# A change to a kernel

A Trainium2 kernel in raw Bass. Each change is traced through the code before it is run; then its result is given, and at the end why.

## The kernel

This version passes the check below. Parts that the changes do not touch are left out, as marked.

~~~python
from contextlib import ExitStack
import numpy as np
import concourse.bass as bass
from concourse import mybir
F32 = mybir.dt.float32
BF16 = mybir.dt.bfloat16
F32R = mybir.dt.float32r
U32 = mybir.dt.uint32
ACT = mybir.ActivationFunctionType
ALU = mybir.AluOpType
AXIS_X = mybir.AxisListType.X
P = 128
N_HEAD = 16
PAGE = 32
ROPE_THETA = 10000.0
TOPK = 2
LN_EPS = 1e-5
RMS_EPS = 1e-8
TOPK_EPS = 1e-6
GATE_MAX = 2.0 ** 100
HALF = 64
PARTS = 3
RUNS = [(0, 0, 3), (0, 1, 2), (0, 2, 1)]
MASK_BIG = -1.0e38
class Engine:
    def __init__(self, engine):
        self.engine, self.past = engine, {}
    def wait_ge(self, sem, value):
        if value > self.past.get(sem.name, 0):
            self.past[sem.name] = value
            self.engine.wait_ge(sem, value)
def due(starts, step, offset=0):
    return [b for b, first in starts.items() if first + offset == step]
def build(nc, x, xT_in, wq2, w_downT, wkv_up, wo, norm_weight, router_wT, sw1, sw2, sb2, b1T_in,
          ew1, ew2, eb2, rope_cos, rope_sin, stack_rows, ident_in, ident_bf_in,
          margin_in, prior_in, region_in, thresholds_in, upto_in, tile_index_in, token_in, place_in, out):
    B, T, E = x.shape
    L = w_downT.shape[0]
    D = E // N_HEAD
    NE, _, H = ew1.shape
    assert E == P and D == 8 and T == 512
    QT = T // P
    NT = B * QT
    HT = H // P
    NP = N_HEAD // 2
    GH = 4
    NG = N_HEAD // GH
    PPB = P // PAGE
    N_MASK = QT * (PPB - 1)
    ROWS_CONST = PARTS + N_MASK
    ROW_TERM = PARTS
    ROW_MASK = ROW_TERM + D * sum(n for _, _, n in RUNS)
    PIECES = 2 * len(RUNS)
    DEPTH = ROW_MASK + N_MASK
    assert DEPTH <= HALF
    SCALE = 1.0 / float(np.sqrt(D))
    VW = 32
    PAIR = 2 * D
    SLOTS = 10
    LAG = 34
    NSTACK = 3
    FT = 2 * P
    ROWS = NT * P + FT
    N_TILES = NT * P * TOPK // FT + NE - 1
    MAX_E_TILES = NT * P // FT
    N_FULL = -(-((B - 2) * T * TOPK - NE * (FT - 1)) // FT)
    NBUF = 4
    NPROB = 14
    N_SHARED = NT // 2
    ROW_W = E + 4
    GROUPS = B * NG
    PER_B = NG * SLOTS
    PER_H = PER_B // 2
    END = GROUPS * SLOTS + LAG
    PROJECT = {(b, s): PER_B * b + (-52, -39)[s] for b in range(B) for s in range(2)}
    PROJECT[1, 1] = PROJECT[1, 0] + 6
    LOADS = {(b, s): PROJECT[b, s] + 13 for b in range(B) for s in range(2)}
    MAXIMA = {(b, half): PER_B * b + PER_H * (half + 1) for b in range(B) for half in range(2)}
    VALUES = {b: PER_B * b + 14 for b in range(B)}
    BASE = {b: LAG + PER_B * (b + 1) for b in range(B)}
    NAMES = ("heads0", "heads1", "attnT", "wo", "stats0", "stats1", "aggr", "norm", "xn", "token", "xnT", "low",
             "router", "gate", "lead", "above", "order", "chosen", "share", "total", "rank",
             "scaled", "row", "rows", "scatter")
    OFFSETS = dict.fromkeys(range(B - 3), (10, 11, 15, 18, 20, 21, 22, 26, 34, 39, 41, 44, 48,
# ... lines 85 to 93 left out
    LATE = (B - 2, B - 1)
    FINISH = {(name, b): BASE[b] + at for b in range(B) for name, at in zip(NAMES, OFFSETS[b], strict=True)}
    SCATTER = {(b, n): FINISH["scatter", b] + (2 * n + 4 * (b == B - 4 and n >= QT) if b < B - 3 else 2 * n // 3 if b == B - 1 else n)
               for b in range(B) for n in range(TOPK * QT)}
    SPLIT = {e: END + e // 2 for e in range(NE)}
    SPLIT_SHARED = END - PER_B
    CUM_FULL = FINISH["row", B - 3]
    PLAN_FULL, PLAN = END, FINISH["rows", B - 1] + 1
    units = [("shared", m) for m in range(4)]
    for u in range(N_FULL):
        units += [("routed", u)] + ([("shared", 4), ("shared", 5)] if u == N_FULL - 1 else [])
    N_EARLY = len(units)
    first_late = len([unit for unit in units if unit[0] == "shared"])
    units += [("routed", u) for u in range(N_FULL, N_TILES)]
    units += [("shared", m) for m in range(first_late, N_SHARED)]
    place_of = {unit: n for n, unit in enumerate(units)}
    N_UNITS = len(units)
    assert N_UNITS == N_SHARED + N_TILES
    SUMS = END + place_of["routed", N_TILES - 1] + 5
    FINAL = {}
    for b in range(B):
        n = place_of["shared", 2 * b + 1]
        FINAL[b] = max(SUMS + b, END + n + 2 if n >= N_EARLY else 0)
    BIAS = {b: END + N_EARLY + 2 + 2 * b for b in range(B)}
    FIRST, LAST = PROJECT[0, 0], FINAL[B - 1] + 2
    def unit_at(n):
        return units[n] if 0 <= n < N_UNITS else (None, None)
    def finishing(name, step):
        return [b for b in range(B) if FINISH[name, b] == step]
    def scores_at(step):
        return (*divmod(step - LAG, SLOTS), *divmod(step, SLOTS))
    def max_key(n):
        return "max", n - n % 2
    def heads_key(b, c):
        return ("heads", b, c) if FINISH["heads0", b] >= END else ("heads", b)
    ring_a, ring_d, tail = {}, {}, {}
    for step in range(FIRST, LAST):
        X, sx, M, s = scores_at(step)
        to_act = [("exp", X * SLOTS + sx + i) for i in range(2)] if 0 <= X < GROUPS and sx % 2 == 0 else []
        to_dve = [max_key(M * SLOTS + s)] if 0 <= M < GROUPS and s % 2 == 0 else []
        to_act += [("maxima", b, half) for b, half in due(MAXIMA, step, 6)]
        to_act += [("values", b) for b in due(VALUES, step)]
        to_act += [("fold", 0)] if step == FIRST else []
        for b, s in due(PROJECT, step):
            to_dve += [("project", b, s)]
        for c in range(2):
# ... lines 140 to 152 left out
    RING_A = len([key for key in ring_a if key not in tail])
    RING_D = len([key for key in ring_d if key not in tail])
    tail_keys = list(tail)
    pooled = {("setup", n): n for n in range(5)}
    for step in range(FIRST, LAST):
# ... lines 158 to 171 left out
    with ctx:
        def sb(name, shape, dt=F32, side="left"):
            return ctx.enter_context(nc.sbuf_tensor(name, shape, dt, side=side))
        def sem(name):
            return ctx.enter_context(nc.semaphore(name))
        psum = ctx.enter_context(nc.psum_tensor("psum", [P, 8, 512], F32))
        A_BANKS, D_PAIRS, PV_BANK, TURN_BANK, TAIL_BANK = (0, 1, 2), (3, 5), 7, 6, 7
        x_tok = sb("x_tok", [P, NT, E])
# ... lines 180 to 202 left out
        W = H + HT * E
        Q_WORDS = K_WORDS = NP * T // 2
        S_WORDS = Q_WORDS + K_WORDS
        recycled = sb("recycled", [P, max(2 * S_WORDS, (NE + 1) * W)])
        w_sb = recycled[:, 0:(NE + 1) * W].rearrange("p (f w) -> p f w", w=W)
        FIRST_FFNS = S_WORDS // W
# ... lines 209 to 231 left out
        def asb(name, shape, dt=F32):
            return att.enter_context(nc.sbuf_tensor(name, shape, dt))
# ... lines 234 to 242 left out
        V_BLOCK = GH * VW + PAIR
# ... lines 244 to 279 left out
        f_stats = sb("f_stats", [P, 2, QT, 6])
        f_moments = sb("f_moments", [P, NT, 2])
        f_rstd = sb("f_rstd", [P, NT])
        f_shift = sb("f_shift", [P, NT])
        y_pair = recycled[:, W:W + B * TOPK * QT * E].rearrange("p (b k q e) -> p b k q e", b=B, k=TOPK, q=QT)
        scr_qk = nc.dram_tensor("scr_qk", [B, 2, PARTS * P, T], BF16, kind="Internal").ap()
        xs_dram = nc.dram_tensor("xs_dram", [NE * ROWS + FT, ROW_W], F32, kind="Internal").ap()
        ys_dram = nc.dram_tensor("ys_dram", [TOPK * NT * P + NBUF * FT, E], F32, kind="Internal").ap()
        scr_m = nc.dram_tensor("scr_m", [B, 2, PARTS * N_HEAD // 2, T], BF16, kind="Internal").ap()
# ... lines 289 to 304 left out
        s_norm, s_mom, s_xn = (sem(n) for n in ("norm", "mom", "xn"))
        s_route, s_rows, s_place = sem("route"), sem("rows"), sem("place")
        s_scatter = [sem(f"scatter{i}") for i in range(2)]
        s_whi, s_wlo, s_whi0, s_wlo0 = (sem(n) for n in ("w_hi", "w_lo", "w_shared_hi", "w_shared_lo"))
        s_plan, s_table = sem("plan"), sem("table")
        s_regend, s_pad, s_padtile, s_token = sem("region_end"), sem("pad"), sem("pad_tile"), sem("token")
        s_spill = sem("spill")
        s_xs = [sem(f"xs_in{i}") for i in range(NBUF)]
        s_ys = [sem(f"ys_out{i}") for i in range(NBUF)]
        s_turn, s_xhi, s_xlo, s_w1, s_w2 = (sem(n) for n in ("x_turned", "x_hi", "x_lo", "w1", "w2"))
        s_hid, s_g, s_o, s_y = sem("hid"), sem("g"), sem("o"), sem("y")
        s_meta, s_ready = sem("y_meta"), sem("y_ready")
        s_bias, s_ysum, s_comb = sem("bias"), sem("y_sum"), sem("combined")
        s_yin = [sem(f"y_in{b}") for b in range(B)]
        s_fvar, s_frstd, s_final, s_out = sem("f_var"), sem("f_rstd"), sem("final"), sem("out")
        pe, act, dve, pool, sp = (Engine(e) for e in (nc.tensor, nc.scalar, nc.vector, nc.gpsimd, nc.sync))
        N_LATE = 16 * 12
        N_ROWS = 16 * 6
        def pool_did(*key):
            return s_pool, pooled[key] + 1
        def bank_of(*key):
            if key in tail:
                return psum[:, TAIL_BANK, :]
            if key in ring_a:
                return psum[:, A_BANKS[ring_a[key] % len(A_BANKS)], :]
            return pair_of_banks(*key)[:, 0, :]
        def pair_of_banks(*key):
            first = D_PAIRS[ring_d[key] % len(D_PAIRS)]
            return psum[:, first:first + 2, :]
        def full(*key):
            return (s_a_full, ring_a[key] + 1) if key in ring_a else (s_d_full, ring_d[key] + 1)
        def done(*key):
            return (s_a_done, ring_a[key] + 1) if key in ring_a else (s_d_done, ring_d[key] + 1)
        def bank_free(*key):
            if key in tail:
                k = tail[key]
                return done(*tail_keys[k - 1]) if k else (s_outT, 2 * B)
            if key in ring_a:
                return s_a_done, ring_a[key] - len(A_BANKS) + 1
            return s_d_done, ring_d[key] - len(D_PAIRS) + 1
        def xn_did(b):
            return (s_xn, 6 * (b - LATE[0]) + 5) if b in LATE else pool_did("xn", b)
        def xn_lo_did(b):
            return (s_xn, 6 * (b - LATE[0]) + 6) if b in LATE else pool_did("xn_lo", b)
        def load_of(b):
            return 16 * 2 * (PIECES + 1) * (b // NSTACK + 1) - (32 if b % NSTACK == 0 else 0)
        def maxima_of(b, half):
            return 32 * (2 * (b // NSTACK) + half + 1)
        def probs_at(G, s):
            return (G * SLOTS + s) % NPROB
        def pv_of_slot(G, s):
            return 4 * G + 1 + (0 if s < GH else 2 if s < 2 * GH else 3)
        def exp_plan(g, s):
            if s < GH:
                return [(g * GH + (s ^ 1), 0, 0)]
            if s < 2 * GH:
                return [(g * GH + (s - GH ^ 1), 1, 0), (g * GH + (s - GH ^ 1), 3, 3 * P)]
            return [(g * GH + (2 * GH + 1 - s) + 2 * i, 2, 2 * P * i) for i in range(2)]
        def max_plan(g, s):
            if s < GH:
                return [(g * GH + s, 3, 0)]
            if s < 2 * GH:
                return [(g * GH + s - GH, 2, 0), (g * GH + s - GH, 0, 3 * P)]
            return [(g * GH + (s - 2 * GH) + 2 * i, 1, 2 * P * i) for i in range(2)]
        tiles_of = lambda b: slice(b * QT, (b + 1) * QT)
        pair_of = lambda m: slice(2 * m, 2 * m + 2)
        rows_of = lambda dram, first: dram[bass.ds(first, FT), :].rearrange("(p j) e -> p j e", p=P)
        def memory_of_attention(engine):
            engine.wait_ge(s_pv, 4 * GROUPS)
            engine.wait_ge(s_mneg, 5 * 2 * B)
            engine.wait_ge(*done("maxima", B - 1, 1))
            engine.wait_ge(*pool_did("low", B - 1, 1))
            for half in range(2):
                engine.wait_ge(s_mst[half], 16 * B)
            for s_ in range(2):
                engine.wait_ge(s_store[s_], 16 * B)
        def slot(s, c):
            return PARTS - 1 - c if s else c
        def stack_piece(b, s, n, pairs=slice(0, NP)):
            n, hp = divmod(n, 2)
            first = RUNS[n][s]
            i, r = b % NSTACK, HALF * hp + ROW_TERM + D * sum(run[2] for run in RUNS[:n])
            src = scr_qk[b, s].rearrange("(r h j) t -> h r j t", h=2, j=NP)[hp]
            return ((q_stack, k_stack)[s][i][r:r + D * RUNS[n][2], pairs, :].rearrange("d j t -> d (j t)"),
                    src[D * first:D * (first + RUNS[n][2]), pairs, :].rearrange("d j t -> d (j t)"))
        def first_stack(dma, s):
            for half in range(2):
                for n in range(PIECES):
                    dma(*stack_piece(0, s, n, slice(half * NP // 2, (half + 1) * NP // 2))
                        ).then_inc(s_stack[0] if half else s_half, 16)
        def sync_program():
            dma = nc.sync.dma_start
            def load_xT(b):
                dma(xT[b % NSTACK][:, :], xT_in[b]).then_inc(s_xT[b % NSTACK], 16)
            def place_rows(i):
                bf = lambda s, first, n: (stack_rows[s, first:first + n, :].bitcast(BF16).unsqueeze(1)
                                          .broadcast_to([n, NP, T]))
                for hp in range(2):
                    r = HALF * hp
                    dma(k_stack[i][r:r + PARTS, :, :], bf(1, 0, PARTS)).then_inc(s_rows_in[i], 16)
                    dma(k_stack[i][r + ROW_MASK:r + DEPTH, :, :], bf(1, PARTS, N_MASK)).then_inc(s_rows_in[i], 16)
                    dma(q_stack[i][r + ROW_MASK:r + DEPTH, :, :], bf(0, PARTS, N_MASK)).then_inc(s_rows_in[i], 16)
            def zero_rows(b):
                i = b % NSTACK
                if b >= NSTACK:
                    sp.wait_ge(*full("exp", PER_B * (b - NSTACK + 1) - 1))
                for hp in range(2):
                    dma(q_stack[i][HALF * hp:HALF * hp + PARTS, :, :],
                        stack_rows[0, 0:PARTS, :].bitcast(BF16).unsqueeze(1).broadcast_to([PARTS, NP, T])
                        ).then_inc(s_stack[i] if b else s_half, 16)
            def load_weights(ffns, landed):
                for f in ffns:
                    w1, w2 = (sw1, sw2) if f == 0 else (ew1[f - 1], ew2[f - 1])
                    dma(w_sb[:, f, 0:H], w1).then_inc(landed, 16)
                    dma(w_sb[:, f, H:W].rearrange("p (t o) -> p t o", o=E),
                        w2.rearrange("(t p) o -> p t o", p=P)).then_inc(landed, 16)
            def load_tile(u):
                full_only = u < N_FULL
                sp.wait_ge(s_table, 1 if full_only else 2)
                row = nc.sync.value_load(table[0:1, 1, u:u + 1], min_val=0, max_val=NE * ROWS)
                if not full_only:
                    sp.wait_ge(s_pad, 16 * (NE + 1))
                for i in range(2):
                    sp.wait_ge(s_scatter[i], 16 * TOPK * QT * (B // 2 - (1 if full_only else 0)))
                if u >= NBUF:
                    sp.wait_ge(s_turn, u - NBUF + 1)
                    sp.wait_ge(s_meta, 5 * (u - NBUF + 1))
                dma(x_in[u % NBUF][:, :, :], rows_of(xs_dram, row)).then_inc(s_xs[u % NBUF], 16)
            late = [(wo_sb[:, :], wo), (nw_col[:, :], norm_weight.rearrange("(p a) -> p a", a=1)),
# ... lines 434 to 448 left out
            for step in range(FIRST, LAST):
                for b, half in due(MAXIMA, step, 7):
                    sp.wait_ge(*done("maxima", b, half))
                    dma(scr_m[b, half], mT[half][:, :]).then_inc(s_mst[half], 16)
                    sp.wait_ge(s_mst[half], 16 * (b + 1))
                    sp.wait_ge(*done(*max_key(PER_B * b + PER_H * (half + 1) - 1)))
                    for hp in range(2):
                        dma(q_stack[b % NSTACK][HALF * hp:HALF * hp + PARTS, 4 * half:4 * half + 4, :],
                            scr_m[b, half].rearrange("(c j h) t -> h c j t", c=PARTS, h=2)[hp]
                            ).then_inc(s_mld[b % NSTACK], 16)
                for b, s in due(PROJECT, step, 11):
                    if (b, s) != (0, 1):
                        sp.wait_ge(*pool_did("low", b, s))
                        dma(scr_qk[b, s].rearrange("(c p) t -> p c t", c=PARTS), parts[s][:, :, :]).then_inc(s_store[s], 16)
                for n in range(PIECES):
                    for b, s in due(LOADS, step, n):
                        if (b, s) != (0, 1):
                            if n == 0:
                                if s == 0 and b > 0:
                                    zero_rows(b)
                                sp.wait_ge(s_store[s], 16 * (b + 1))
                            if b:
                                dma(*stack_piece(b, s, n)).then_inc(s_stack[b % NSTACK], 16)
                            elif n == 0:
                                first_stack(dma, s)
                for b in due(VALUES, step, 2):
                    if b + NSTACK < B:
                        sp.wait_ge(*full("values", b))
                        load_xT(b + NSTACK)
                if step == LOADS[1, 0] + PIECES:
# ... lines 479 to 490 left out
                for n, f in enumerate([0, *range(1, FIRST_FFNS), *range(2 * FIRST_FFNS, NE + 1)]):
                    if step == LAG + PER_B * (B - 2) + 4 * n:
                        sp.wait_ge(*full("exp", PER_B * (B - 2) - 1))
                        load_weights([f], s_weights if f else s_w_shared)
                for n, f in enumerate(range(FIRST_FFNS, 2 * FIRST_FFNS)):
                    if step == LAG + PER_B * (B - 1) + 4 * n:
                        sp.wait_ge(*full("exp", PER_B * (B - 1) - 1))
                        load_weights([f], s_weights)
                if step == END:
                    memory_of_attention(sp)
                    for u in range(NBUF):
                        load_tile(u)
                    dma(b2_rows[:, 0, :], sb2.rearrange("(a n) -> a n", a=1).broadcast_to([P, E])).then_inc(s_b2, 16)
                    dma(b2_rows[:, 1:, :], eb2.unsqueeze(0).broadcast_to([P, NE, E])).then_inc(s_b2, 16)
                if step == PLAN:
                    sp.wait_ge(s_padtile, 1)
                    dma(rows_of(xs_dram, NE * ROWS), pad[:, :, :]).then_inc(s_pad, 16)
                    sp.wait_ge(s_regend, 1)
                    for e_ in range(NE):
                        first = nc.sync.value_load(region_end[0:1, e_:e_ + 1], min_val=0, max_val=NE * ROWS - FT)
                        dma(rows_of(xs_dram, first), pad[:, :, :]).then_inc(s_pad, 16)
                kind, u = unit_at(step - END)
                if kind == "routed" and u + NBUF < N_TILES:
                    load_tile(u + NBUF)
            for r in range(NBUF):
                sp.wait_ge(s_ys[r], 16 * 2 * len(range(r, N_TILES, NBUF)))
            sp.wait_ge(s_w2, N_TILES)
            sp.wait_ge(s_wlo, NE)
            for b in range(B):
                for k in range(TOPK):
                    first = k * NT * P + b * T
                    dma(y_pair[:, b, k, :, :],
                        ys_dram[first:first + T, :].rearrange("(q p) e -> p q e", p=P)).then_inc(s_yin[b], 16)
            out_v = out.rearrange("b (q p) e -> b p q e", p=P)
            for b in range(B):
                sp.wait_ge(s_final, QT * (b + 1))
                dma(out_v[b], x_tok[:, b * QT:(b + 1) * QT, :]).then_inc(s_out, 16)
            sp.wait_ge(s_out, 16 * B)
        def tensor_program():
            mm, turn = nc.tensor.matmul, nc.tensor.transpose
            def exp_scores(G, s, i):
                b, g = divmod(G, NG)
                key = ("exp", G * SLOTS + s)
                plan = exp_plan(g, s)
                if i < len(plan):
                    h, kt, at = plan[i]
                    j, hp = divmod(h, 2)
                    rows = slice(HALF * hp, HALF * hp + DEPTH)
                    pe.wait_ge(*bank_free(*key))
                    pe.wait_ge(s_mld[b % NSTACK], maxima_of(b, g // 2))
                    ins = mm(bank_of(*key)[:, at:at + T - kt * P], k_stack[b % NSTACK][rows, j, kt * P:(kt + 1) * P],
# ... lines 542 to 545 left out
            def max_scores(G, s, i):
# ... lines 547 to 550 left out
                if i < len(plan):
# ... lines 552 to 556 left out
                    pe.wait_ge(s_rows_in[b % NSTACK], N_ROWS)
                    if b == 0 and g < NG // 2:
                        pe.wait_ge(s_half, 16 * 2 * (PIECES + 1))
                    else:
# ... lines 561 to 583 left out
            def hidden(n, w, xh, xl):
                for i in range(2):
                    bank = psum[:, (2 * n + i) % 4, :]
                    pe.wait_ge(s_g, 2 * (n - 2) + i + 1)
                    for c in range(2):
                        at = slice((2 * i + c) * P, (2 * i + c + 1) * P)
                        dst = bank[:, c * FT:(c + 1) * FT]
                        mm(dst, w[:, 0, at], xh, start=True, stop=False)
                        mm(dst, w[:, 0, at], xl, start=False, stop=False)
                        ins = mm(dst, w[:, 1, at], xh, start=False, stop=True)
                    ins.then_inc(s_hid, 1)
            def project_out(n, w2):
                bank = psum[:, 4 + n % 2, :]
                pe.wait_ge(s_g, 2 * n + 2)
                pe.wait_ge(s_y, n - 1)
                for j in range(2):
                    for t4 in range(HT):
                        ins = mm(bank[:, j * P:(j + 1) * P], g_f[n % 2][:, t4, j * P:(j + 1) * P], w2[:, t4, :],
                                 start=(t4 == 0), stop=(t4 == HT - 1))
                ins.then_inc(s_o, 1)
# ... lines 604 to 736 left out
        def scalar_program():
            activate = nc.scalar.activation
            def relu(n, bias):
                for t4 in range(HT):
                    k, c = divmod(t4, 2)
                    act.wait_ge(s_hid, 2 * n + k + 1)
                    act.wait_ge(s_o, n - 1)
                    ins = activate(g_f[n % 2][:, t4, :], psum[:, (2 * n + k) % 4, c * FT:(c + 1) * FT],
                                   ACT.Relu, bias=bias(t4))
                    if c == 1:
                        ins.then_inc(s_g, 1)
            nc.scalar.dma_start(wq_sb[:, :, :], wq2).then_inc(s_wq, 16)
            for step in range(FIRST, LAST):
# ... lines 750 to 813 left out
                for b in finishing("token", step):
                    act.wait_ge(s_late, N_LATE)
                    act.wait_ge(s_scatter[b % 2], 16 * TOPK * QT * (b // 2))
                    activate(xn[b % 2][:, :, E + 1], token[:, b * QT:(b + 1) * QT], ACT.Copy).then_inc(s_token, 1)
                if step == SPLIT_SHARED:
                    act.wait_ge(s_w_shared, 32)
                    act.wait_ge(s_late, N_LATE)
                    activate(w1_shared[:, 0, :], w_sb[:, 0, 0:H], ACT.Copy, scale=nw_col[:, 0:1]).then_inc(s_whi0, 1)
                for e in due(SPLIT, step):
                    act.wait_ge(s_weights, 16 * 2 * NE)
                    memory_of_attention(act)
                    activate(w1_split[:, e, 0, :], w_sb[:, e + 1, 0:H], ACT.Copy, scale=nw_col[:, 0:1]
                             ).then_inc(s_whi, 1)
                n = step - END
                kind, u = unit_at(n + 1)
                if kind == "routed":
                    memory_of_attention(act)
                    act.wait_ge(s_turn, u + 1)
                    if u >= 2:
                        act.wait_ge(s_hid, 2 * (place_of["routed", u - 2] + 1))
                    activate(x_hi[u % 2][:, :], psum[:, TURN_BANK, 0:FT], ACT.Copy
                             ).then_inc(s_xhi, 1)
                kind, u = unit_at(n)
                if kind == "shared":
                    act.wait_ge(*pool_did("low", B - 1, 1))
                    relu(n, lambda t4: b1T[:, t4:t4 + 1])
                if kind == "routed":
                    act.wait_ge(s_table, 1 if u < N_FULL else 2)
                    expert = nc.scalar.value_load(table[0:1, 0, u:u + 1], min_val=0, max_val=NE - 1)
                    relu(n, lambda t4: b1T[:, bass.ds((expert + 1) * HT + t4, 1)])
                    if u >= 2:
                        act.wait_ge(s_o, place_of["routed", u - 2] + 1)
                    activate(w2_cur[u % 2][:, :, :].rearrange("p t o -> p (t o)"),
                             w_sb[:, bass.ds(expert + 1, 1), H:W].squeeze(1), ACT.Copy).then_inc(s_w2, 1)
                for b in due(FINAL, step, 1):
                    act.wait_ge(s_frstd, 2 * b + 2)
                    for t in range(b * QT, (b + 1) * QT):
                        activate(x_tok[:, t, :], x_tok[:, t, :], ACT.Identity, bias=f_shift[:, t:t + 1],
                                 scale=f_rstd[:, t:t + 1]).then_inc(s_final, 1)
        def vector_program():
            v = nc.vector
            def plan_full_tiles():
                memory_of_attention(dve)
                n = N_FULL
                index = tile_index[:, 0:n, :]
                per_tile = lambda a: a[:, :].unsqueeze(1).broadcast_to([P, n, NE])
                dve.wait_ge(s_plan, 1)
                v.tensor_tensor(over[:, :, :], cum_full[:, :].unsqueeze(2).broadcast_to([P, NE, MAX_E_TILES]),
                                thresholds[:, :, :], ALU.is_gt).then_inc(s_plan, 1)
                dve.wait_ge(s_plan, 2)
                v.tensor_reduce(n_tiles[:, :], over[:, :, :], AXIS_X, ALU.add).then_inc(s_plan, 1)
                dve.wait_ge(s_plan, 3)
                v.tensor_tensor(cum_all[:, :, :], n_tiles[:, :].unsqueeze(1).broadcast_to([P, NE, NE]),
                                upto[:, :, :], ALU.mult).then_inc(s_plan, 1)
                dve.wait_ge(s_plan, 4)
                v.tensor_reduce(cum[:, :], cum_all[:, :, :], AXIS_X, ALU.add).then_inc(s_plan, 1)
# ... lines 870 to 872 left out
                dve.wait_ge(s_plan, 6)
                v.tensor_tensor(passed_n[:, 0:n, :], passed[:, 0:n, :], per_tile(n_tiles), ALU.mult).then_inc(s_plan, 1)
                dve.wait_ge(s_plan, 8)
                v.tensor_reduce(t_before[:, 0:n], passed_n[:, 0:n, :], AXIS_X, ALU.add).then_inc(s_plan, 1)
# ... lines 877 to 881 left out
                v.tensor_tensor(t_before[:, 0:n], tile_index[:, 0:n, 0], t_before[:, 0:n], ALU.subtract
                                ).then_inc(s_plan, 1)
                v.tensor_scalar(t_row[:, 0:n], t_expert[:, 0:n], float(ROWS), None, ALU.mult).then_inc(s_plan, 1)
                v.tensor_copy(table[:, 0, 0:n], t_expert[:, 0:n]).then_inc(s_plan, 1)
                dve.wait_ge(s_plan, 13)
                v.scalar_tensor_tensor(out=t_row[:, 0:n], in0=t_before[:, 0:n], scalar=float(FT), in1=t_row[:, 0:n],
                                       op0=ALU.mult, op1=ALU.add).then_inc(s_plan, 1)
                dve.wait_ge(s_plan, 15)
                v.tensor_copy(table[:, 1, 0:n], t_row[:, 0:n]).then_inc(s_table, 1)
            def plan_other_tiles():
# ... lines 892 to 908 left out
                v.tensor_tensor(cum_all[:, :, :], left[:, :].unsqueeze(1).broadcast_to([P, NE, NE]),
                                upto[:, :, :], ALU.mult).then_inc(s_plan, 1)
                dve.wait_ge(s_plan, 21)
                v.tensor_reduce(cum[:, :], cum_all[:, :, :], AXIS_X, ALU.add).then_inc(s_plan, 1)
                dve.wait_ge(s_plan, 22)
                v.tensor_tensor(passed[:, 0:n, :], index, per_tile(cum), ALU.is_ge).then_inc(s_plan, 1)
                dve.wait_ge(s_plan, 23)
                v.tensor_tensor(passed_n[:, 0:n, :], passed[:, 0:n, :], per_tile(weight), ALU.mult).then_inc(s_plan, 1)
                dve.wait_ge(s_plan, 24)
                v.tensor_reduce(t_before[:, others], passed_n[:, 0:n, :], AXIS_X, ALU.add).then_inc(s_plan, 1)
                v.tensor_reduce(t_expert[:, others], passed[:, 0:n, :], AXIS_X, ALU.add).then_inc(s_plan, 1)
                dve.wait_ge(s_plan, 26)
                v.scalar_tensor_tensor(out=t_before[:, others], in0=tile_index[:, 0:n, 0], scalar=gone[:, 0:1],
                                       in1=t_before[:, others], op0=ALU.add, op1=ALU.subtract).then_inc(s_plan, 1)
                v.tensor_scalar(t_row[:, others], t_expert[:, others], float(ROWS), None, ALU.mult).then_inc(s_plan, 1)
                v.tensor_scalar(table[:, 0, others], t_expert[:, others], float(NE - 1), None, ALU.min
                                ).then_inc(s_plan, 1)
                dve.wait_ge(s_plan, 29)
                v.scalar_tensor_tensor(out=t_row[:, others], in0=t_before[:, others], scalar=float(FT),
                                       in1=t_row[:, others], op0=ALU.mult, op1=ALU.add).then_inc(s_plan, 1)
                dve.wait_ge(s_plan, 30)
                v.tensor_scalar(table[:, 1, others], t_row[:, others], float(NE * ROWS), None, ALU.min
# ... lines 931 to 938 left out
            for step in range(FIRST, LAST):
# ... lines 940 to 1001 left out
                for b in finishing("heads1", step):
                    if heads_key(b, 1) not in tail:
# ... lines 1004 to 1011 left out
                        v.tensor_tensor(attn[:, :, :].rearrange("p j (h d) -> p (j h) d", d=D), heads[:, :, 0:D],
                                        rsum[:, :].unsqueeze(2).broadcast_to([P, 4 * N_HEAD, D]),
                                        ALU.mult).then_inc(s_d_done, 1)
                for c in range(2):
                    for b in finishing(f"heads{c}", step):
                        if heads_key(b, c) in tail:
# ... lines 1018 to 1023 left out
                            v.tensor_tensor(attn[:, 2 * c:2 * c + 2, :].rearrange("p j (h d) -> p (j h) d", d=D),
                                            heads[:, :, 0:D],
                                            rsum[:, 0:2 * N_HEAD].unsqueeze(2).broadcast_to([P, 2 * N_HEAD, D]),
                                            ALU.mult).then_inc(s_d_done, 1)
                for b in finishing("wo", step):
                    rows = x_tok[:, b * QT:(b + 1) * QT, :]
# ... lines 1030 to 1033 left out
                for k in range(2):
                    for b in finishing(f"stats{k}", step):
# ... lines 1036 to 1040 left out
                        for j in (2 * k, 2 * k + 1):
                            v.bn_stats(stats[:, j, :], x_tok[:, b * QT + j, :]).then_inc(s_mom, 1)
                for b in finishing("aggr", step):
                    dve.wait_ge(s_mom, 2 * QT * b + QT)
                    for j in range(QT):
                        v.bn_aggr(moments[:, j, :], stats[:, j, :]).then_inc(s_mom, 1)
                for b in finishing("xn", step):
                    if b in LATE:
# ... lines 1049 to 1055 left out
                        dve.wait_ge(*pool_did("norm", b, 5))
                        dve.wait_ge(s_scatter[b % 2], 16 * TOPK * QT * (b // 2))
                        v.tensor_tensor(xn[b % 2][:, :, 0:E], x_tok[:, b * QT:(b + 1) * QT, :],
                                        rms[:, :].unsqueeze(2).broadcast_to([P, QT, E]), ALU.mult).then_inc(s_xn, 1)
                for b in finishing("low", step):
                    if b in LATE:
# ... lines 1062 to 1125 left out
                for b in finishing("row", step):
# ... lines 1127 to 1131 left out
                    dve.wait_ge(s_route, 16 * b + 15)
                    v.tensor_reduce(row_f[:, :, :], picked[:, TOPK:, :, :], AXIS_X, ALU.add).then_inc(s_route, 1)
                for b in finishing("rows", step):
                    tiles = slice(b * QT, (b + 1) * QT)
# ... lines 1136 to 1142 left out
                if step == SPLIT_SHARED + 1:
                    dve.wait_ge(s_whi0, 1)
                    v.scalar_tensor_tensor(out=w1_shared[:, 1, :], in0=w_sb[:, 0, 0:H], scalar=nw_col[:, 0:1],
                                           in1=w1_shared[:, 0, :].bitcast(F32), op0=ALU.mult, op1=ALU.subtract
                                           ).then_inc(s_wlo0, 1)
                if step == PLAN_FULL:
                    plan_full_tiles()
                if step == PLAN:
                    plan_other_tiles()
                for e in due(SPLIT, step):
                    dve.wait_ge(s_whi, e + 1)
                    v.scalar_tensor_tensor(out=w1_split[:, e, 1, :], in0=w_sb[:, e + 1, 0:H], scalar=nw_col[:, 0:1],
                                           in1=w1_split[:, e, 0, :].bitcast(F32), op0=ALU.mult, op1=ALU.subtract
                                           ).then_inc(s_wlo, 1)
                n = step - END
                kind, u = unit_at(n + 1)
                if kind == "routed":
                    dve.wait_ge(s_table, 1 if u < N_FULL else 2)
                    dve.wait_ge(s_wlo, NE)
                    expert[u] = v.value_load(table[0:1, 0, u:u + 1], min_val=0, max_val=NE - 1)
                    if u >= 2:
                        dve.wait_ge(s_hid, 2 * (place_of["routed", u - 2] + 1))
                    v.tensor_copy(w1_cur[u % 2][:, :, :],
                                  w1_split[:, bass.ds(expert[u], 1), :, :].squeeze(1)).then_inc(s_w1, 1)
                kind, u = unit_at(n - 2)
                sums = psum[:, 4 + n % 2, 0:FT].rearrange("p (j e) -> p j e", j=2)
                if kind == "shared":
                    dve.wait_ge(s_o, n - 1)
                    dve.wait_ge(*xn_did(u // 2))
                    if u >= first_late:
                        dve.wait_ge(s_bias, B)
                    v.tensor_tensor(x_tok[:, pair_of(u), :], sums, x_tok[:, pair_of(u), :], ALU.add).then_inc(s_y, 1)
                if kind == "routed":
                    dve.wait_ge(s_o, n - 1)
                    dve.wait_ge(s_b2, 32)
                    dve.wait_ge(s_ys[u % NBUF], 16 * 2 * (u // NBUF))
                    v.tensor_tensor(y_out[u % NBUF][:, :, :], sums,
                                    b2_rows[:, bass.ds(expert[u] + 1, 1), :].broadcast_to([P, 2, E]), ALU.add
                                    ).then_inc(s_y, 1)
                kind, u = unit_at(n + 1)
                if kind == "routed":
                    dve.wait_ge(s_xhi, u + 1)
                    v.tensor_tensor(x_lo[u % 2][:, :], psum[:, TURN_BANK, 0:FT],
                                    x_hi[u % 2][:, :].bitcast(F32), ALU.subtract).then_inc(s_xlo, 1)
                kind, u = unit_at(n - 2)
                if kind == "routed":
                    dve.wait_ge(s_y, n - 1)
                    v.tensor_tensor(y_out[u % NBUF][:, :, :], y_out[u % NBUF][:, :, :],
                                    y_share[u % NBUF][:, :].unsqueeze(2).broadcast_to([P, 2, E]), ALU.mult
                                    ).then_inc(s_ready, 1)
                kind, u = unit_at(n)
                if kind == "routed":
# ... lines 1195 to 1199 left out
                                           ).then_inc(s_meta, 1)
                    dve.wait_ge(s_meta, 5 * u + 1)
                    dve.wait_ge(s_ready, u - NBUF + 1)
                    dve.wait_ge(s_ys[u % NBUF], 16 * 2 * (u // NBUF))
                    v.scalar_tensor_tensor(out=y_row_f[:, :], in0=second[:, :], scalar=float(NT * P),
                                           in1=x_meta(1), op0=ALU.mult, op1=ALU.add).then_inc(s_meta, 1)
                    v.tensor_tensor(y_share[u % NBUF][:, :], second[:, :], x_meta(3), ALU.mult).then_inc(s_meta, 1)
                    dve.wait_ge(s_meta, 5 * u + 2)
                    dve.wait_ge(s_spill, 1)
                    v.tensor_tensor(y_row[u % NBUF][:, :], y_row_f[:, :], spill[:, u % NBUF, :], ALU.min
                                    ).then_inc(s_meta, 1)
                    dve.wait_ge(s_meta, 5 * u + 3)
                    v.tensor_tensor(y_share[u % NBUF][:, :], y_share[u % NBUF][:, :], x_meta(2), ALU.add
                                    ).then_inc(s_meta, 1)
                for b in due(FINAL, step):
                    dve.wait_ge(s_ysum, b + 1)
                    dve.wait_ge(s_y, place_of["shared", 2 * b + 1] + 1)
                    v.tensor_tensor(x_tok[:, tiles_of(b), :], x_tok[:, tiles_of(b), :], y_pair[:, b, 0, :, :],
                                    ALU.add).then_inc(s_comb, 1)
                    dve.wait_ge(s_comb, 9 * b + 1)
                    for j in range(QT):
                        v.bn_stats(f_stats[:, b % 2, j, :], x_tok[:, b * QT + j, :]).then_inc(s_comb, 1)
                    dve.wait_ge(s_comb, 9 * b + 5)
                    for j in range(QT):
                        v.bn_aggr(f_moments[:, b * QT + j, :], f_stats[:, b % 2, j, :]).then_inc(s_comb, 1)
                    dve.wait_ge(s_comb, 9 * b + 9)
                    v.tensor_scalar(f_rstd[:, tiles_of(b)], f_moments[:, tiles_of(b), 1], LN_EPS, None, ALU.add)
                    v.tensor_scalar(f_shift[:, tiles_of(b)], f_moments[:, tiles_of(b), 0], -1.0, None, ALU.mult
                                    ).then_inc(s_fvar, 1)
        def gpsimd_program():
            g = nc.gpsimd
            for i in range(2):
                pool.wait_ge(s_pool, 2 * i)
                g.memset(v_aug[i][:, :, :], 0.0).then_inc(s_pool, 1)
                pool.wait_ge(s_pool, 2 * i + 1)
                g.memset(v_of[i][:, :, :, :, D:D + 1], 1.0).then_inc(s_pool, 1)
            pool.wait_ge(s_pool, 4)
            g.memset(minus_half[:, :], -0.5).then_inc(s_pool, 1)
            for step in range(FIRST, LAST):
                for b, s_ in due(PROJECT, step, 3):
                    if (b, s_) != (0, 1):
                        pool.wait_ge(s_pool, pooled["rope", b, s_])
                        pool.wait_ge(*done("project", b, s_))
                        g.tensor_tensor(turned[s_][:, :], turned[s_][:, :], raw[s_][:, :], ALU.add).then_inc(s_pool, 1)
                for b, s_ in due(PROJECT, step, 7):
                    if (b, s_) != (0, 1):
                        pool.wait_ge(s_pool, pooled["rest1", b, s_])
                        pool.wait_ge(s_high, 2 * b + s_ + 1)
                        g.tensor_tensor(raw[s_][:, :], turned[s_][:, :], parts[s_][:, slot(s_, 0), :], ALU.subtract
                                        ).then_inc(s_pool, 1)
                for b, s_ in due(PROJECT, step, 8):
                    if (b, s_) != (0, 1):
                        pool.wait_ge(s_pool, pooled["mid", b, s_])
                        g.tensor_copy(parts[s_][:, slot(s_, 1), :], raw[s_][:, :]).then_inc(s_pool, 1)
                for b, s_ in due(PROJECT, step, 9):
                    if (b, s_) != (0, 1):
                        pool.wait_ge(s_pool, pooled["low", b, s_])
                        g.tensor_tensor(parts[s_][:, slot(s_, 2), :], raw[s_][:, :], parts[s_][:, slot(s_, 1), :], ALU.subtract
                                        ).then_inc(s_pool, 1)
                for b in finishing("norm", step):
                    var = moments[:, :, 1]
                    rows = x_tok[:, b * QT:(b + 1) * QT, :]
                    at = iter(range(8))
                    pool.wait_ge(s_pool, pooled["norm", b, next(at)])
# ... lines 1264 to 1276 left out
                    pool.wait_ge(s_pool, pooled["norm", b, next(at)])
                    g.tensor_tensor(rms[:, :], rstd[:, :], rstd[:, :], ALU.mult).then_inc(s_pool, 1)
                    pool.wait_ge(s_pool, pooled["norm", b, next(at)])
                    g.tensor_tensor(rms[:, :], rms[:, :], var, ALU.mult).then_inc(s_pool, 1)
                    pool.wait_ge(s_pool, pooled["norm", b, next(at)])
                    g.tensor_scalar(rms[:, :], rms[:, :], RMS_EPS, None, ALU.add).then_inc(s_pool, 1)
                    pool.wait_ge(s_pool, pooled["norm", b, next(at)])
                    g.tensor_tensor(rms[:, :], rms[:, :], minus_half[:, :], ALU.pow).then_inc(s_pool, 1)
                for b in finishing("xn", step):
                    if b not in LATE:
                        pool.wait_ge(s_pool, pooled["xn", b])
                        pool.wait_ge(s_scatter[b % 2], 16 * TOPK * QT * (b // 2))
                        g.tensor_tensor(xn[b % 2][:, :, 0:E], x_tok[:, b * QT:(b + 1) * QT, :],
                                        rms[:, :].unsqueeze(2).broadcast_to([P, QT, E]), ALU.mult).then_inc(s_pool, 1)
                for b in finishing("low", step):
                    if b not in LATE:
# ... lines 1293 to 1295 left out
                        g.tensor_tensor(flat(xnT_lo), xnT[:, :], flat(xnT_hi).bitcast(F32), ALU.subtract
                                        ).then_inc(s_pool, 1)
                kind, u = unit_at(step - END - 2)
                if kind == "routed":
                    pool.wait_ge(s_ready, u + 1)
                    pool.wait_ge(s_meta, 5 * u + 5)
                    for j in range(2):
                        g.indirect_dma_start(ys_dram, bass.IndirectOffsetOnAxis(y_row[u % NBUF][:, j:j + 1], 0),
                                             y_out[u % NBUF][:, j, :], None).then_inc(s_ys[u % NBUF], 16)
                for n in range(TOPK * QT):
                    for b in range(B):
                        if step == SCATTER[b, n]:
                            j, k = divmod(n, TOPK)
                            pool.wait_ge(s_rows, b + 1)
                            pool.wait_ge(s_token, b + 1)
                            g.indirect_dma_start(
                                xs_dram, bass.IndirectOffsetOnAxis(row_of[:, k, b * QT + j:b * QT + j + 1], 0),
                                xn[b % 2][:, j, :], None).then_inc(s_scatter[b % 2], 16)
                for b in due(BIAS, step):
                    pool.wait_ge(s_pool, len(pooled))
                    pool.wait_ge(s_bias, b)
                    pool.wait_ge(s_y, N_EARLY)
                    pool.wait_ge(*xn_did(b))
                    pool.wait_ge(s_b2, 32)
                    g.tensor_tensor(x_tok[:, b * QT:(b + 1) * QT, :], x_tok[:, b * QT:(b + 1) * QT, :],
                                    b2_rows[:, 0:1, :].broadcast_to([P, QT, E]), ALU.add).then_inc(s_bias, 1)
                for b in due(FINAL, step):
                    pool.wait_ge(s_bias, B)
                    for i in ((0, 1) if b == 0 else (b + 1,)):
                        if i < B:
                            pool.wait_ge(s_yin[i], 16 * TOPK)
                            g.tensor_tensor(y_pair[:, i, 0, :, :], y_pair[:, i, 0, :, :], y_pair[:, i, 1, :, :],
                                            ALU.add).then_inc(s_ysum, 1)
                    of_b = tiles_of(b)
                    pool.wait_ge(s_fvar, b + 1)
                    g.tensor_tensor(f_rstd[:, of_b], f_rstd[:, of_b], minus_half[:, :], ALU.pow).then_inc(s_frstd, 1)
                    pool.wait_ge(s_frstd, 2 * b + 1)
                    g.tensor_tensor(f_shift[:, of_b], f_shift[:, of_b], f_rstd[:, of_b], ALU.mult
                                    ).then_inc(s_frstd, 1)
        sync_program()
        tensor_program()
        scalar_program()
        vector_program()
        gpsimd_program()
_INS = ["L0_attn_x", "L0_attn_xT", "L0_attn_wq2", "L0_attn_w_downT", "L0_attn_wkv_up", "L0_attn_wo",
        "L0_ffn_norm_weight", "L0_ffn_router_wT", "L0_ffn_sw1", "L0_ffn_sw2", "L0_ffn_sb2", "L0_ffn_b1T",
        "L0_ffn_ew1", "L0_ffn_ew2", "L0_ffn_eb2"]
def columns(E):
    pair, half, d = np.meshgrid(np.arange(N_HEAD // 2), np.arange(2), np.arange(E // N_HEAD), indexing="ij")
    return (pair * 2 * (E // N_HEAD) + half * (E // N_HEAD) + d).transpose(2, 1, 0).ravel()
def laid_out(inputs):
    x, wq, wk, wo = (inputs[f"L0_attn_{n}"] for n in ("x", "wq", "wk_up", "wo"))
    E = x.shape[2]
# ... lines 1349 to 1360 left out
def shape_constants(T, E, n_expert, n_token):
    D = E // N_HEAD
# ... lines 1363 to 1392 left out
def kernel(**inputs):
# ... lines 1394 to 1399 left out
    def give(name, a):
        a = _np.ascontiguousarray(a)
        arrays[name] = a
        args.append(nc.dram_tensor(name, a.shape, _mybir.dt.from_np(a.dtype), kind="ExternalInput").ap())
# ... lines 1404 to 1406 left out
    B, T, E = inputs["L0_attn_x"].shape
    for i, a in enumerate(shape_constants(T, E, inputs["L0_ffn_ew1"].shape[0], B * T)):
        give(f"const_{i}", a)
    args.append(nc.dram_tensor("out", (B, T, E), F32, kind="ExternalOutput").ap())
# ... lines 1411 to 1414 left out
~~~

## The check

Each version is built for the chip and then run in the instruction-level simulator with its race detector on. The run must end, and the outputs must be finite and agree with the reference within bounds. A version can fail by a data race, a semaphore race, a deadlock, NaN or inf, wrong values, a read of memory that it has not written, or a refusal by the build. The simulator fills memory that was never written with NaN and refuses most reads of bytes that still belong to an earlier tile.

## Change 1, to the kernel above

~~~diff
--- before.py
+++ after.py
@@ -114,6 +114,7 @@
     for b in range(B):
         n = place_of["shared", 2 * b + 1]
         FINAL[b] = max(SUMS + b, END + n + 2 if n >= N_EARLY else 0)
+    ROWS_FIRST = [b for b in range(B) if FINAL[b] - 1 < END + place_of["shared", 2 * b + 1] + 2]
     BIAS = {b: END + N_EARLY + 2 + 2 * b for b in range(B)}
     FIRST, LAST = PROJECT[0, 0], FINAL[B - 1] + 2
     def unit_at(n):
@@ -317,6 +318,7 @@
         s_bias, s_ysum, s_comb = sem("bias"), sem("y_sum"), sem("combined")
         s_yin = [sem(f"y_in{b}") for b in range(B)]
         s_fvar, s_frstd, s_final, s_out = sem("f_var"), sem("f_rstd"), sem("final"), sem("out")
+        s_last = sem("last_tiles")
         pe, act, dve, pool, sp = (Engine(e) for e in (nc.tensor, nc.scalar, nc.vector, nc.gpsimd, nc.sync))
         N_LATE = 16 * 12
         N_ROWS = 16 * 6
@@ -523,7 +525,9 @@
                         ys_dram[first:first + T, :].rearrange("(q p) e -> p q e", p=P)).then_inc(s_yin[b], 16)
             out_v = out.rearrange("b (q p) e -> b p q e", p=P)
             for b in range(B):
-                sp.wait_ge(s_final, QT * (b + 1))
+                sp.wait_ge(s_final, QT * (b + 1) - (2 if b == B - 1 else 0))
+                if b == B - 1:
+                    sp.wait_ge(s_last, 2)
                 dma(out_v[b], x_tok[:, b * QT:(b + 1) * QT, :]).then_inc(s_out, 16)
             sp.wait_ge(s_out, 16 * B)
         def tensor_program():
@@ -847,7 +851,7 @@
                              w_sb[:, bass.ds(expert + 1, 1), H:W].squeeze(1), ACT.Copy).then_inc(s_w2, 1)
                 for b in due(FINAL, step, 1):
                     act.wait_ge(s_frstd, 2 * b + 2)
-                    for t in range(b * QT, (b + 1) * QT):
+                    for t in range(b * QT, (b + 1) * QT - (2 if b == B - 1 else 0)):
                         activate(x_tok[:, t, :], x_tok[:, t, :], ACT.Identity, bias=f_shift[:, t:t + 1],
                                  scale=f_rstd[:, t:t + 1]).then_inc(s_final, 1)
         def vector_program():
@@ -1171,6 +1175,8 @@
                     dve.wait_ge(*xn_did(u // 2))
                     if u >= first_late:
                         dve.wait_ge(s_bias, B)
+                        if u % 2 and u // 2 in ROWS_FIRST:
+                            dve.wait_ge(s_comb, 9 * (u // 2) + 1)
                     v.tensor_tensor(x_tok[:, pair_of(u), :], sums, x_tok[:, pair_of(u), :], ALU.add).then_inc(s_y, 1)
                 if kind == "routed":
                     dve.wait_ge(s_o, n - 1)
@@ -1212,12 +1218,8 @@
                     v.tensor_tensor(y_share[u % NBUF][:, :], y_share[u % NBUF][:, :], x_meta(2), ALU.add
                                     ).then_inc(s_meta, 1)
                 for b in due(FINAL, step):
-                    dve.wait_ge(s_ysum, b + 1)
                     dve.wait_ge(s_y, place_of["shared", 2 * b + 1] + 1)
-                    v.tensor_tensor(x_tok[:, tiles_of(b), :], x_tok[:, tiles_of(b), :], y_pair[:, b, 0, :, :],
-                                    ALU.add).then_inc(s_comb, 1)
-                    dve.wait_ge(s_comb, 9 * b + 1)
-                    for j in range(QT):
+                    for j in (2, 3):
                         v.bn_stats(f_stats[:, b % 2, j, :], x_tok[:, b * QT + j, :]).then_inc(s_comb, 1)
                     dve.wait_ge(s_comb, 9 * b + 5)
                     for j in range(QT):
@@ -1226,6 +1228,19 @@
                     v.tensor_scalar(f_rstd[:, tiles_of(b)], f_moments[:, tiles_of(b), 1], LN_EPS, None, ALU.add)
                     v.tensor_scalar(f_shift[:, tiles_of(b)], f_moments[:, tiles_of(b), 0], -1.0, None, ALU.mult
                                     ).then_inc(s_fvar, 1)
+                for b in due(FINAL, step, -1):
+                    dve.wait_ge(s_ysum, b + 1)
+                    dve.wait_ge(s_y, place_of["shared", 2 * b + (0 if b in ROWS_FIRST else 1)] + 1)
+                    v.tensor_tensor(x_tok[:, tiles_of(b), :], x_tok[:, tiles_of(b), :], y_pair[:, b, 0, :, :],
+                                    ALU.add).then_inc(s_comb, 1)
+                    dve.wait_ge(s_comb, 9 * b + 1)
+                    for j in (0, 1):
+                        v.bn_stats(f_stats[:, b % 2, j, :], x_tok[:, b * QT + j, :]).then_inc(s_comb, 1)
+                if step == FINAL[B - 1] + 1:
+                    dve.wait_ge(s_frstd, 2 * B)
+                    for t in range(NT - 2, NT):
+                        v.tensor_scalar(x_tok[:, t, :], x_tok[:, t, :], f_rstd[:, t:t + 1], f_shift[:, t:t + 1],
+                                        ALU.mult, ALU.add).then_inc(s_last, 1)
         def gpsimd_program():
             g = nc.gpsimd
             for i in range(2):
@@ -1319,14 +1334,18 @@
                     pool.wait_ge(s_b2, 32)
                     g.tensor_tensor(x_tok[:, b * QT:(b + 1) * QT, :], x_tok[:, b * QT:(b + 1) * QT, :],
                                     b2_rows[:, 0:1, :].broadcast_to([P, QT, E]), ALU.add).then_inc(s_bias, 1)
+                if step == FINAL[0] - 1:
+                    pool.wait_ge(s_yin[0], 16 * TOPK)
+                    g.tensor_tensor(y_pair[:, 0, 0, :, :], y_pair[:, 0, 0, :, :], y_pair[:, 0, 1, :, :],
+                                    ALU.add).then_inc(s_ysum, 1)
                 for b in due(FINAL, step):
-                    pool.wait_ge(s_bias, B)
-                    for i in ((0, 1) if b == 0 else (b + 1,)):
+                    for i in ((b + 2,) if b else (1, 2)):
                         if i < B:
                             pool.wait_ge(s_yin[i], 16 * TOPK)
                             g.tensor_tensor(y_pair[:, i, 0, :, :], y_pair[:, i, 0, :, :], y_pair[:, i, 1, :, :],
                                             ALU.add).then_inc(s_ysum, 1)
                     of_b = tiles_of(b)
+                    pool.wait_ge(s_bias, B)
                     pool.wait_ge(s_fvar, b + 1)
                     g.tensor_tensor(f_rstd[:, of_b], f_rstd[:, of_b], minus_half[:, :], ALU.pow).then_inc(s_frstd, 1)
                     pool.wait_ge(s_frstd, 2 * b + 1)
~~~

### Trace

1. The hunks in order.
- H1: new list `ROWS_FIRST`, batches with `FINAL[b] - 1 < END + place_of["shared", 2b+1] + 2`.
- H2: new semaphore `s_last`.
- H3: SP store of the last batch waits `s_final >= QT*B - 2` and `s_last >= 2`.
- H4: ACT normalises only two tiles of batch B-1.
- H5: the DVE add of odd late shared units waits `s_comb >= 9b+1` for b in `ROWS_FIRST`.
- H6: the DVE block at `FINAL[b]` loses the `s_ysum` wait, the `y_pair` add and the wait `s_comb >= 9b+1`; `bn_stats` covers j = 2, 3.
- H7: new DVE block at `FINAL[b]-1` (add, `bn_stats` j = 0, 1); new `tensor_scalar` on tiles NT-2, NT-1 raising `s_last`.
- H8: Pool sums `y_pair[0]` at `FINAL[0]-1`, later pairs one batch earlier; the `s_bias` wait moves below the sums.

2. Numbers. B and NE are not printed; lines of sync_program, gpsimd_program and scalar_program are left out. QT = 4, `N_SHARED = 2B`, `first_late = 6`. Let L = `place_of["routed", N_TILES-1]`. Late shared m sits at L+1+(m-6). `SUMS = END+L+5`. With step measured from END+L: for b <= 2, FINAL = 5+b. For b >= 3, n = L+2b-4, so FINAL = max(5+b, 2b-2): b=3: 8, b=4: 9, b=5: 10, b=6: 11, b=7: 12. FINAL[b] = FINAL[b-1]+1 through b = 7. The add of unit 2b+1 is at 2b-2. `ROWS_FIRST`: 4+b < 2b-2 gives b >= 7; b=6 gives 10 < 10, false. With B = 8 the list is [7]; that value is an assumption.

3. DVE program order in one step: shared add, the block `due(FINAL, step)`, then `due(FINAL, step, -1)`. At step FINAL[b]: block F(b), then A(b+1). Increments of `s_comb`: A(0) gives 1, 2, 3; F(0) gives 4, 5 (stats), 6 to 9 (aggr); A(1) gives 10 = 9*1+1, 11, 12; F(1) 13, 14 = 9+5, up to 18. For b=7: 64, 66, 68, 72. The constants 9b+1, 9b+5, 9b+9 agree with this order, provided F(b-1) precedes A(b), which holds since FINAL[b]-1 >= FINAL[b-1].

4. Does F(b) read tiles 2, 3 after the add that A(b) wrote? The wait `s_comb >= 9b+1` left F, but A(b) holds `dve.wait_ge(s_comb, 9 * b + 1)` right after the add, earlier on the same queue. That wait covers all later DVE reads.

5. Shared adds against A(b). For b=6: shared 13 is added at step 10, A(6) runs at step 10 after it and waits `s_y >= place(13)+1`; each unit raises `s_y` once in unit order, all on DVE, so the value means that unit finished. For b=7: shared 14 at step 11, A(7) at step 11 waits `s_y >= place(14)+1`. Shared 15 at step 12 writes tiles 30, 31 after A(7) wrote them; H5 waits 64, already reached. F(7) waits `s_y >= place(15)+1` before stats on j = 2, 3. A(7) stats read tiles 28, 29, disjoint from `pair_of(15)`. Addition order changes only rounding.

6. `f_stats[:, b%2]`: A(b) rewrites rows 0, 1 read by the aggr of b-2, which finished before the wait `9(b-2)+9`. A(b) uses the other half from F(b-1). No clash.

7. Deadlock between DVE and Pool? A(0) at FINAL[0]-1 needs `s_ysum >= 1`; Pool gives it at that step after `s_yin[0]`, which needs SP past `s_ys`, `s_w2`, `s_wlo`. The last scatter is Pool step L+2, fed by DVE `s_ready` at L+2, before step 4. BIAS steps: `END+N_EARLY+2+2b`; any that fall later in Pool's order wait only on `s_y >= N_EARLY`, `xn_did`, `s_b2` and `s_pool`, none behind A. At FINAL[0] Pool sums 1, 2 before waiting `s_fvar >= 1`; DVE does F(0) then A(1) needing 2. At FINAL[b], A(b+1) needs b+2, given at FINAL[b-1] (sum b+1 is increment b+2). Last: sum 7 at FINAL[5], total 8. No cycle.

8. Bias against A(b) on `x_tok`. Pool writes `x_tok` of batch b with `s_bias`. Before, the bias was ordered by `pool.wait_ge(s_bias, B)` ahead of the `s_ysum` increments. Now that wait comes after the first sums. Is A(0) ordered behind the bias? DVE itself executes `dve.wait_ge(s_bias, B)` for `u >= first_late`. Shared 6 sits at L+1 and is added at step 3; A(0) is at step 4. So DVE has seen all B biases before any A. This needs B >= 4, which `range(B - 3)` and the units `("shared", 4), ("shared", 5)` with late units imply. It also shows all BIAS steps can complete before then, as in the printed base code where the same wait stands.

9. `y_pair` aliases `recycled`. Pool's sum reads only after `s_yin[i] >= 32`, both DMAs of that batch; SP issued them after `s_w2` and `s_wlo`. Sums for different i touch disjoint bytes. Could `s_ysum >= b+1` be met by a different increment? All come from Pool in order 0, 1, 2, and so on. The Trainium skill, "GPSIMD Engine Reference", warns that consecutive Pool instructions are no barrier between cores, but each core handles its own partitions of each instruction in turn, so a later sum cannot be complete on all cores before an earlier one. Sums 1 and 2 are adjacent with only the `s_yin[2]` wait between; the base code issued 0 and 1 the same way on one engine's counter, and the count still names the prefix.

10. New tail. At FINAL[B-1]+1 = LAST-1, inside the loop. DVE waits `s_frstd >= 2B`, so `f_rstd` and `f_shift` of the last batch are written. It computes x*rstd + shift, equal to ACT's scale and bias form. Both pointer scalars are fp32 in SBUF, start partition 0, same dtype as "VectorE: DVE Perf Modes" of the Trainium skill requires. The write to tiles 30, 31 follows their stats reads, finished by the wait 72. ACT writes tiles 28, 29 only. SP waits `s_final >= 30` (28 + 2, the final total) and `s_last >= 2`.

11. `f_rstd`, `f_shift` in F(b): unchanged, ordered by `s_fvar`. ACT's normalisation of b waits `s_frstd >= 2b+2`, downstream of F(b), so it follows A(b) and shared 2b+1. One more semaphore: the total cannot be formed from the printed lines.

12. No fault was followed to a failure. The riskiest new access is A(0)'s add into `x_tok` after the moved `s_bias` wait, closed by `dve.wait_ge(s_bias, B)` at shared unit 6 one step earlier; next is shared 15 after A(7), closed by A(7)'s own wait for `s_comb >= 64`. The forecast is a pass, with B = 8 assumed.

Verdict before the run: it passes the check (chance of passing: 88 in 100).

### Result

The version passed the check.

## Why change 1 passed

A near version failed with a semaphore race:

~~~text
SemaphoreRace: DVE (I-11323) increments semaphore 196:final from 28 to 29 and is not ordered after SP (I-1157)'s wait for it >= 20, which can be met by Activation (I-8358) (incremented it to 17), Activation (I-8359) (incremented it to 18), Activation (I-8360) (incremented it to 19), Activation (I-8361) (incremented it to 20) and also by Activation (I-8358) (incremented it to 17), Activation (I-8359) (incremented it to 18), Activation (I-8360) (incremented it to 19) and this update: on hardware the wait may pass after either.
~~~

From that version to this one:

~~~diff
--- before.py
+++ after.py
@@ -319,4 +319,5 @@
         s_yin = [sem(f"y_in{b}") for b in range(B)]
         s_fvar, s_frstd, s_final, s_out = sem("f_var"), sem("f_rstd"), sem("final"), sem("out")
+        s_last = sem("last_tiles")
         pe, act, dve, pool, sp = (Engine(e) for e in (nc.tensor, nc.scalar, nc.vector, nc.gpsimd, nc.sync))
         N_LATE = 16 * 12
@@ -525,5 +526,7 @@
             out_v = out.rearrange("b (q p) e -> b p q e", p=P)
             for b in range(B):
-                sp.wait_ge(s_final, QT * (b + 1))
+                sp.wait_ge(s_final, QT * (b + 1) - (2 if b == B - 1 else 0))
+                if b == B - 1:
+                    sp.wait_ge(s_last, 2)
                 dma(out_v[b], x_tok[:, b * QT:(b + 1) * QT, :]).then_inc(s_out, 16)
             sp.wait_ge(s_out, 16 * B)
@@ -1238,5 +1241,5 @@
                     for t in range(NT - 2, NT):
                         v.tensor_scalar(x_tok[:, t, :], x_tok[:, t, :], f_rstd[:, t:t + 1], f_shift[:, t:t + 1],
-                                        ALU.mult, ALU.add).then_inc(s_final, 1)
+                                        ALU.mult, ALU.add).then_inc(s_last, 1)
         def gpsimd_program():
             g = nc.gpsimd
~~~

The most fragile place is the release of the output stores. Before the change, ACT alone incremented `s_final`, so `sp.wait_ge(s_final, QT * (b + 1))` meant that every tile up to batch b was normalised. The change moves tiles `NT - 2` and `NT - 1` to a DVE `tensor_scalar`.

The near version let that instruction raise `s_final` too. It waits only on `dve.wait_ge(s_frstd, 2 * B)`, which orders it after Pool, not after ACT's writes of batch 4 or SP's wait for them. The message names the pair: DVE I-11323 against SP I-1157's wait for 20, which is batch 4. That wait could be met by ACT's increments up to 19 plus the DVE update, so the store could start before ACT I-8361 finished its tile (not run on a chip).

The rule comes from the message: a wait value must be reachable by one set of increments only. This version keeps it with `.then_inc(s_last, 1)`, so ACT stays the only producer of `s_final`. The last store waits `QT * (b + 1) - 2` on `s_final`, ACT's full total (30 for B = 8), and `sp.wait_ge(s_last, 2)`, DVE's full total.

The moved `pool.wait_ge(s_bias, B)` is covered by `dve.wait_ge(s_bias, B)` at shared unit 6, one step before the first `y_pair` add.

The trace in hindsight. Step 10 decided it: it checked both waits of the last store, but never said why `s_last` must be separate from `s_final`. Step 12 therefore ranked the `s_bias` move as riskiest, not the place where the near version broke. Step 7 is false in "wait only on `s_y >= N_EARLY`, `xn_did`, `s_b2` and `s_pool`": the block also holds `pool.wait_ge(s_bias, b)`, met by Pool's own earlier increments, so no cycle arises. Step 1 is false for pair 1 in "later pairs one batch earlier": that sum stays at `FINAL[0]`, and only pairs 2 and up move one batch earlier. The counts in steps 2, 3, 5 and 10 recount correctly. Steps 2, 5, 7 and 10 rested on the guess B = 8; the increment from 28 to 29 in the message fits it. The pass settles step 11's semaphore total, and step 9's ordering in the simulator only.

To carry over. When part of one engine's work moves to a second engine, check every wait on the semaphore that work increments, including the waits for earlier batches: a count below the total, fed by two unordered engines, no longer names which tiles are finished.
